# A change to a kernel

A Trainium2 kernel in Tile for eight cores. Each change is traced through the code before it is run; then its result is given, and at the end why.

## The inputs

From the reference program:

~~~python
kernel_name = 'mk_xattn_seq_d1_seqx_r4_30b351'
~~~

The reference program's inputs, by name, type and shape, before any split over the cores:

~~~text
x: bfloat16 [128, 128, 320]
ctx_2048: bfloat16 [128, 128, 512]
L0_xattn_to_q_w: bfloat16 [320, 320]
L0_xattn_to_k_w: bfloat16 [512, 320]
L0_xattn_to_v_w: bfloat16 [512, 320]
L0_xattn_to_k_object_w: bfloat16 [512, 320]
L0_xattn_to_v_object_w: bfloat16 [512, 320]
L0_xattn_to_k_others_w: bfloat16 [512, 320]
L0_xattn_to_v_others_w: bfloat16 [512, 320]
L0_xattn_to_k_ip_w: bfloat16 [512, 320]
L0_xattn_to_v_ip_w: bfloat16 [512, 320]
L0_xattn_to_out_w: bfloat16 [320, 320]
L0_xattn_to_out_b: bfloat16 [320]
~~~

## The kernel

This version passes the check below.

~~~python
from concourse import mybir, bass
from concourse.libnrt import get_dma_mask_from_physical, logical_to_physical_core_id, PhysicalAddress
from concourse.masks import make_identity
P = 128
BF = mybir.dt.bfloat16
F32 = mybir.dt.float32
AF = mybir.ActivationFunctionType
ALU = mybir.AluOpType
AX = mybir.AxisListType
NB, S, C, CA, H, D = 16, 128, 320, 512, 20, 16
SEGS = [(0, 77), (77, 81), (81, 85), (85, 128)]
PFX = "L0_xattn_to_"
WK = ["k_w", "k_object_w", "k_others_w", "k_ip_w"]
WV = ["v_w", "v_object_w", "v_others_w", "v_ip_w"]
NCHUNK = 8
PER = NB // NCHUNK
NLAND = 4
MANUAL = {mybir.EngineType.SP, mybir.EngineType.Pool}
def input_shard_spec():
    return {}
def kernel(tc, ins, outs):
    nc = tc.nc
    x, ctx = ins["x"], ins["ctx_2048"]
    out = outs[0]
    ov = out.rearrange("b q c -> q b c")
    w = {k[len(PFX):]: v for k, v in ins.items() if k.startswith(PFX)}
    NG = NB // 4
    with (
        tc.sbuf_pool(name="const", bufs=1) as const,
        tc.sbuf_pool(name="big", bufs=1) as big,
        tc.sbuf_pool(name="work", bufs=2) as work,
        tc.psum_pool(name="ps", bufs=2) as ps,
    ):
        wq = const.tile([P, 6, C], BF, name="wq")
        wkv = [const.tile([P, 4, 6 * P], BF, name=f"wkv{s}") for s in range(4)]
        wo = const.tile([P, 3, C], BF, name="wo")
        bias = const.tile([P, C], BF, name="bias")
        xTs = [big.tile([P, 5, 256], BF, name=f"xT{g}") for g in range(NG)]
        cTs = [big.tile([P, 4, 512], BF, name=f"cT{g}") for g in range(NG)]
        vaug = [big.tile([P, 4, 4, H, D + 1], BF, name=f"vaug{i}") for i in range(2)]
        st = [big.tile([P, 4, H, D + 1], BF, name=f"st{i}") for i in range(2)]
        mine = [big.tile([P, PER, C], BF, name=f"mine{j}") for j in range(NCHUNK)]
        land = [big.tile([P, 7, PER, C], BF, name=f"land{j}") for j in range(NLAND)]
        ident = const.tile([P, P], BF, name="ident")
        mk = const.tile([P, 4], F32, name="mk")
        me = const.tile([P, 1], F32, name="me")
        mo = const.tile([P, 1], F32, name="mo")
        spsum = ps.tile([P, 4, 512], F32, name="s", tag="s", bufs=1)
        pid = nc.sync.partition_id()
        def load_xT(g):
            src = x[bass.ds(pid * NB + 4 * g, 4)].rearrange("b (i t) c -> (b i) (t c)", t=2)
            nc.sync.dma_start_transpose(out=xTs[g][:], in_=src)
        def load_cT(g):
            nc.sync.dma_start_transpose(out=cTs[g][:], in_=ctx[bass.ds(pid * NB + 4 * g, 4)].rearrange("b s c -> (b s) c"))
        def load_xn(g):
            xn = work.tile([P, 4, C], BF, name="xn")
            nc.sync.dma_start(out=xn[:], in_=x[bass.ds(pid * NB + 4 * g, 4)].rearrange("b q c -> q b c"))
            return xn
        def load_k(eng, s):
            eng.dma_start(out=wkv[s][:, :, 0:C], in_=w[WK[s]].rearrange("(k p) c -> p k c", p=P))
        def load_v(eng, s):
            eng.dma_start(out=wkv[s][:, :, C:2 * C], in_=w[WV[s]].rearrange("(k p) c -> p k c", p=P))
        qw, ow = w["q_w"], w["out_w"]
        nc.scalar.dma_start(out=wq[:, 0:2, :], in_=qw[0:256].rearrange("(k p) c -> p k c", p=P))
        nc.scalar.dma_start(out=wq[0:64, 2, :], in_=qw[256:320])
        nc.scalar.dma_start(out=wq[64:128, 3, :], in_=qw[0:64])
        nc.scalar.dma_start(out=wq[:, 4:6, :], in_=qw[64:320].rearrange("(k p) c -> p k c", p=P))
        load_k(nc.scalar, 0)
        load_xT(0)
        load_cT(0)
        load_k(nc.scalar, 3)
        load_k(nc.scalar, 1)
        load_k(nc.scalar, 2)
        load_v(nc.scalar, 0)
        load_v(nc.sync, 3)
        load_v(nc.sync, 1)
        load_v(nc.sync, 2)
        nc.scalar.dma_start(out=wo[:, 0:2, :], in_=ow[0:256].rearrange("(k p) c -> p k c", p=P))
        nc.scalar.dma_start(out=wo[0:64, 2, :], in_=ow[256:320])
        nc.scalar.dma_start(out=wo[64:128, 2, :], in_=ow[256:320])
        nc.scalar.dma_start(out=bias[:], in_=w["out_b"][:].unsqueeze(0).to_broadcast([P, C]))
        for g in range(1, NG):
            load_xT(g)
            load_cT(g)
        nc.vector.memset(wq[64:128, 2, :], 0.0)
        nc.vector.memset(wq[0:64, 3, :], 0.0)
        nc.gpsimd.memset(mk[:], 1.0)
        nc.gpsimd.affine_select(out=mk[:], in_=mk[:], pattern=[[-32, 4]], compare_op=ALU.is_ge, fill=0.0, base=0, channel_multiplier=1)
        nc.gpsimd.affine_select(out=mk[:], in_=mk[:], pattern=[[32, 4]], compare_op=ALU.is_ge, fill=0.0, base=15, channel_multiplier=-1)
        nc.vector.tensor_reduce(out=me[:], in_=mk[:], axis=AX.X, op=ALU.add)
        nc.vector.tensor_scalar(mo[:], me[:], -1.0, 1.0, ALU.mult, ALU.add)
        make_identity(nc, ident[:])
        nc.vector.memset(vaug[0][:], 0.0)
        nc.vector.memset(st[0][:, :, :, D:D + 1], 1.0)
        nc.vector.memset(st[1][:, :, :, D:D + 1], 1.0)
        nc.gpsimd.memset(vaug[1][:], 0.0)
        for s in (0, 3, 1, 2):
            nc.gpsimd.tensor_copy(wkv[s][:, :, 704:768], wkv[s][:, :, 256:320])
        for s in (0, 3, 1, 2):
            nc.gpsimd.tensor_copy(wkv[s][:, :, 640:704], wkv[s][:, :, 320:384])
        def misc(shape, dt=F32):
            return ps.tile(shape, dt, name="m", tag="m")
        def proj(g, res):
            xT, cT = xTs[g], cTs[g]
            q = work.tile([P, 5, 256], BF, name="q")
            ke = work.tile([P, 5, 256], BF, name="ke")
            ko = work.tile([P, 5, 256], BF, name="ko")
            kr = work.tile([P, 3, 512], BF, name="kr")
            va, s1 = vaug[g % 2], st[g % 2]
            res[g] = (q, ke, ko, va)
            ks = {0: [(0, 0), (1, 1), (2, 2)], 1: [(3, 2), (4, 3), (5, 4)]}
            cv = cT[:].rearrange("p k (b s) -> p k b s", b=4)
            def kvproj(col, half=None):
                pk = misc([P, 4, 128])
                for s, (a, b) in enumerate(SEGS):
                    if half is None:
                        for k in range(4):
                            nc.tensor.matmul(pk[:, :, a:b], lhsT=wkv[s][:, k, col:col + 128], rhs=cv[:, k, :, a:b],
                                             start=k == 0, stop=k == 3)
                    else:
                        for z in range(2):
                            for k in range(4):
                                nc.tensor.matmul(pk[:, 2 * z:2 * z + 2, a:b], lhsT=wkv[s][:, k, half[z]:half[z] + 128],
                                                 rhs=cv[:, k, 2 * z:2 * z + 2, a:b], start=k == 0, stop=k == 3)
                return pk[:].rearrange("p b s -> p (b s)")
            for m in range(2):
                pq = misc([P, 512])
                for par in range(2):
                    for n, (kw, kx) in enumerate(ks[par]):
                        nc.tensor.matmul(pq[:, par * 256:par * 256 + 256], lhsT=wq[:, kw, m * 128:m * 128 + 128],
                                         rhs=xT[:, kx, :], start=n == 0, stop=n == 2)
                nc.vector.tensor_copy(q[:, 2 * m:2 * m + 2, :].rearrange("p z (b i t) -> p t (z b) i", b=2, t=2),
                                      pq[:].rearrange("p (t b i) -> p t b i", t=2, b=4))
                yield
            pq = misc([P, 256])
            for par in range(2):
                for n, (kw, kx) in enumerate(ks[par]):
                    for z in range(2):
                        nc.tensor.matmul(pq[64 * z:64 * z + 64, par * 128:par * 128 + 128], lhsT=wq[:, kw, 256:320],
                                         rhs=xT[:, kx, z * 128:z * 128 + 128], start=n == 0, stop=n == 2)
            nc.vector.tensor_copy(q[:, 4, :].rearrange("p (b i t) -> p t b i", b=2, t=2),
                                  pq[:].rearrange("p (t b i) -> p t b i", t=2, b=2))
            yield
            for m in range(2):
                pk = kvproj(128 * m)
                for dst, msk in ((ke, me), (ko, mo)):
                    nc.scalar.activation(dst[:, 2 * m:2 * m + 2, :].rearrange("p z f -> p (z f)"), pk, AF.Copy, scale=msk[:])
                yield
            pk = kvproj(256, (256, 640))
            nc.vector.tensor_scalar(ke[0:64, 4, :], pk[0:64, 0:256], me[0:64], None, ALU.mult)
            nc.scalar.activation(ko[0:64, 4, :], pk[0:64, 0:256], AF.Copy, scale=mo[0:64])
            nc.vector.tensor_scalar(ke[64:128, 4, :], pk[64:128, 256:512], me[64:128], None, ALU.mult)
            nc.scalar.activation(ko[64:128, 4, :], pk[64:128, 256:512], AF.Copy, scale=mo[64:128])
            nc.scalar.copy(kr[64:128, 0, 0:256], pk[64:128, 0:256])
            nc.scalar.copy(kr[0:64, 0, 256:512], pk[0:64, 256:512])
            yield
            for m in range(2):
                pk = kvproj(384 + 128 * m)
                nc.scalar.copy(kr[:, 1 + m], pk)
                yield
            for b in range(4):
                tv = misc([P, C], BF)
                rr = slice(64, 128) if b < 2 else slice(0, 64)
                nc.tensor.transpose(tv[:, 0:64], kr[rr, 0, b * 128:b * 128 + 128], ident[rr, rr])
                nc.tensor.transpose(tv[:, 64:192], kr[:, 1, b * 128:b * 128 + 128], ident[:])
                nc.tensor.transpose(tv[:, 192:320], kr[:, 2, b * 128:b * 128 + 128], ident[:])
                nc.vector.tensor_copy(s1[:, b, :, 0:D], tv[:].rearrange("p (h d) -> p h d", d=D))
                if b % 2:
                    if b == 3:
                        for s, (lo, hi) in enumerate(SEGS):
                            nc.sync.dma_start(out=va[lo:hi, :, s], in_=s1[lo:hi])
                    yield
        res, pts, xbs, ots, ons, tps = {}, {}, {}, {}, {}, {}
        def s_unit(i):
            p, u = divmod(i, 5)
            g, z = divmod(p, 2)
            q, ke, ko, va = res[g]
            sp = spsum[:, :, 256 * (i % 2):256 * (i % 2) + 256]
            for e, kk in enumerate((ke, ko)):
                for r in range(4):
                    rr = slice(32 * r, 32 * r + 32)
                    if u == 2:
                        row, c0 = 4, z * 128
                    else:
                        row, c0 = 2 * (u % 3 if u < 2 else u - 3) + (u > 2), z * 128
                    nc.tensor.matmul(sp[:, r, e * 128:e * 128 + 128], lhsT=kk[rr, row, c0:c0 + 128],
                                     rhs=q[rr, row, c0:c0 + 128], start=True, stop=True, tile_position=(32 * r, 0))
            pt = work.tile([P, 4, 256], BF, name="pt", bufs=6)
            nc.scalar.activation(pt[:], sp, AF.Exp, scale=0.25)
            pts[i] = pt
        def pv(p, n, gi):
            g, z = divmod(p, 2)
            b = z + 2 * n
            va = res[g][3]
            if gi == 0:
                ons[p, n] = (work.tile([P, 4, C], BF, name="on"), work.tile([P, 4 * H], F32, name="rl"))
            on, rl = ons[p, n]
            h0, nh = ((0, 7), (7, 7), (14, 6))[gi]
            o = ps.tile([P, 7, 4, D + 1], F32, name="o", tag="o")
            for j in range(nh):
                h = h0 + j
                if h < 16:
                    r, e = (h % 8) // 2, h % 2
                    pt = pts[5 * p + 3 * n + h // 8]
                else:
                    r, e = 2 * n + (h - 16) // 2, h % 2
                    pt = pts[5 * p + 2]
                nc.tensor.matmul(o[:, j], lhsT=pt[:, r, e * 128:e * 128 + 128], rhs=va[:, b, :, h, :], start=True, stop=True)
            rv = rl[:, 4 * h0:4 * (h0 + nh)].rearrange("p (h s) -> p h s", s=4)
            nc.vector.reciprocal(rv, o[:, 0:nh, :, D])
            nc.vector.tensor_tensor(on[:].rearrange("p s (h d) -> p h s d", d=D)[:, h0:h0 + nh],
                                    o[:, 0:nh, :, 0:D], rv.unsqueeze(3).to_broadcast([P, nh, 4, D]), ALU.mult)
            if gi == 2:
                t2 = work.tile([P, 2, C], BF, name="t2")
                nc.gpsimd.tensor_tensor(t2[:], on[:, 0:2], on[:, 2:4], ALU.add)
                os_ = work.tile([P, C], BF, name="os")
                nc.gpsimd.tensor_tensor(os_[:], t2[:, 0], t2[:, 1], ALU.add)
                ons[p, n] = os_
        def trans(p):
            tp = misc([P, 5, 128], BF)
            for n in range(2):
                os_ = ons[p, n]
                for m in range(2):
                    nc.tensor.transpose(tp[:, 2 * n + m], os_[:, m * 128:m * 128 + 128], ident[:])
                nc.tensor.transpose(tp[64 * n:64 * n + 64, 4], os_[:, 256:320], ident[:])
            ot = work.tile([P, 5, 128], BF, name="ot")
            nc.vector.tensor_copy(ot[:], tp[:])
            ots[p] = ot
        def oproj(p):
            g, z = divmod(p, 2)
            ot = ots[p]
            for n in range(2):
                po = misc([P, C])
                rr = slice(64 * n, 64 * n + 64)
                nc.tensor.matmul(po[:], lhsT=ot[:, 2 * n], rhs=wo[:, 0], start=True, stop=False)
                nc.tensor.matmul(po[:], lhsT=ot[:, 2 * n + 1], rhs=wo[:, 1], start=False, stop=False)
                nc.tensor.matmul(po[:], lhsT=ot[rr, 4], rhs=wo[rr, 2], start=False, stop=True)
                nc.vector.tensor_tensor(mine[p][:, n], po[:], xbs[g][1][:, z + 2 * n], ALU.add)
        def residual_load(g):
            xbs[g] = (load_xn(g), work.tile([P, 4, C], F32, name="xb"))
        def residual(g, z):
            xn, xb = xbs[g]
            nc.gpsimd.tensor_tensor(xb[:, z:z + 3:2], xn[:, z:z + 3:2], bias[:].unsqueeze(1).to_broadcast([P, 2, C]), ALU.add)
        def obatches(r, j):
            b0 = r * NB + 4 * (j // 2) + j % 2
            return ov[:, b0:b0 + 3:2, :]
        def oothers(j, n):
            return out.rearrange("(r b) q c -> q r b c", r=8)[:, 1:8, 4 * (j // 2) + j % 2 + 2 * n, :]
        def exchange(cc, j, first):
            l, sem = land[j % NLAND], cc.sems[j % NLAND]
            for arm in tc.SwitchCoreId([mybir.EngineType.Pool, mybir.EngineType.SP], n=256):
                r = arm.logical % 8
                if r == 0:
                    if first:
                        cc.wait_entry_barrier(synchronizes=[])
                    nc.sync.dma_start(out=obatches(0, j), in_=mine[j][:])
                    cc.wait_inc(sem, 80, acquire=[l[:]])
                    for n in range(2):
                        nc.sync.dma_start(out=oothers(j, n), in_=l[:, :, n])
                else:
                    ph = logical_to_physical_core_id(arm.logical - r, arm.pa.node_id, trn_type="TRN2")
                    pa = PhysicalAddress.from_phys(ph)
                    mask = get_dma_mask_from_physical(arm.pa.phys, ph)
                    cc.remote_dma(l[:, r - 1], mine[j][:], remote_sem=sem,
                                  pid=pa.pnc, routing_id=pa.rid, dma_engine_mask=mask)
        NP = 2 * NG
        todo = {}
        def at(i, f, *a):
            todo.setdefault(i, []).append((f, a))
        for p in range(NP):
            b = 5 * p
            for u in range(5):
                at(b + u, s_unit, b + u)
            for n, gi, k in ((0, 0, 2), (0, 1, 3), (0, 2, 4), (1, 0, 5), (1, 1, 6), (1, 2, 6)):
                at(b + k, pv, p, n, gi)
            at(b + 8, residual, p // 2, p % 2)
            at(b + 9, trans, p)
            at(b + 10, oproj, p)
        last = max(todo)
        for _ in proj(0, res):
            pass
        residual_load(0)
        def gather(cc, j, first):
            at(min(5 * j + 14, last), exchange, cc, j, first)
        feed = iter(())
        def run(lo, hi):
            nonlocal feed
            for i in range(lo, hi):
                if i % 10 == 0 and i // 10 + 1 < NG:
                    feed = proj(i // 10 + 1, res)
                    residual_load(i // 10 + 1)
                for f, a in todo.get(i, ()):
                    f(*a)
                next(feed, None)
        sched = tc.manual_schedule(engines=MANUAL)
        sched.__enter__()
        cut = 5 * 3 + 15
        run(0, 10)
        for g in range(NG):
            nc.gpsimd.tensor_copy(land[0][0:1, 0, 0, g:g + 1], xTs[g][0:1, 4, 0:1])
            nc.gpsimd.tensor_copy(land[0][0:1, 0, 1, g:g + 1], cTs[g][0:1, 3, 0:1])
        with tc.collective(replica_groups=[list(range(8))], shared_outs=[l[:] for l in land], sems=NLAND, alternate_barrier_sems=True) as cc:
            for j in range(NLAND):
                gather(cc, j, j == 0)
            run(10, cut)
        with tc.collective(replica_groups=[list(range(8))], shared_outs=[l[:] for l in land], sems=NLAND, alternate_barrier_sems=True) as cc:
            for j in range(NLAND, NCHUNK):
                gather(cc, j, j == NLAND)
            run(cut, last + 1)
        sched.__exit__(None, None, None)
~~~

## The check

Each version is built for the chip and then run in the instruction-level simulator with its race detector on. The run must end, and the outputs must be finite and agree with the reference within bounds. A version can fail by a data race, a semaphore race, a deadlock, NaN or inf, wrong values, a read of memory that it has not written, or a refusal by the build. The simulator fills memory that was never written with NaN and refuses most reads of bytes that still belong to an earlier tile. Tile gives a tile its slot at its first write; tiles of one tag take their slots in the order in which the code first writes them, while other ready work may be reordered; a deadlock over slots is found when the kernel is built. The race detector takes semaphore waits and drains, with what follows from them, as order. Queue order serves between TensorE's matmuls and transposes, except in the row-tile case below; on another engine it does not order a compute instruction's write after an earlier compute instruction's read, whatever the distance. It also counts as data races, when nothing orders them, two engines on one PSUM bank and 32-partition quadrant, reads included; two matmuls from different row tiles of one tiling mode into one bank and quadrant; and two Pool instructions in which different Q7 cores both read or both write the same 16 partitions, the cores being counted from each operand's start partition. A wait on an engine's compute instruction covers its earlier compute instructions. Most reads of SBUF or PSUM bytes last written under another tensor's name are refused, padding included.

## Change 1, to the kernel above

~~~diff
--- before.py
+++ after.py
@@ -15,6 +15,7 @@
 NCHUNK = 8
 PER = NB // NCHUNK
 NLAND = 4
+SEND, STORE = 12, 16
 MANUAL = {mybir.EngineType.SP, mybir.EngineType.Pool}
 def input_shard_spec():
     return {}
@@ -68,20 +69,16 @@
         load_k(nc.scalar, 0)
         load_xT(0)
         load_cT(0)
-        load_k(nc.scalar, 3)
-        load_k(nc.scalar, 1)
-        load_k(nc.scalar, 2)
-        load_v(nc.scalar, 0)
-        load_v(nc.sync, 3)
-        load_v(nc.sync, 1)
-        load_v(nc.sync, 2)
-        nc.scalar.dma_start(out=wo[:, 0:2, :], in_=ow[0:256].rearrange("(k p) c -> p k c", p=P))
-        nc.scalar.dma_start(out=wo[0:64, 2, :], in_=ow[256:320])
-        nc.scalar.dma_start(out=wo[64:128, 2, :], in_=ow[256:320])
-        nc.scalar.dma_start(out=bias[:], in_=w["out_b"][:].unsqueeze(0).to_broadcast([P, C]))
-        for g in range(1, NG):
-            load_xT(g)
-            load_cT(g)
+        for i in (3, 1, 2):
+            load_k(nc.sync, i)
+        for i in (0, 3, 1, 2):
+            load_v(nc.sync, i)
+        load_xT(1)
+        load_cT(1)
+        nc.sync.dma_start(out=wo[:, 0:2, :], in_=ow[0:256].rearrange("(k p) c -> p k c", p=P))
+        nc.sync.dma_start(out=wo[0:64, 2, :], in_=ow[256:320])
+        nc.sync.dma_start(out=wo[64:128, 2, :], in_=ow[256:320])
+        nc.sync.dma_start(out=bias[:], in_=w["out_b"][:].unsqueeze(0).to_broadcast([P, C]))
         nc.vector.memset(wq[64:128, 2, :], 0.0)
         nc.vector.memset(wq[0:64, 3, :], 0.0)
         nc.gpsimd.memset(mk[:], 1.0)
@@ -246,23 +243,27 @@
             return ov[:, b0:b0 + 3:2, :]
         def oothers(j, n):
             return out.rearrange("(r b) q c -> q r b c", r=8)[:, 1:8, 4 * (j // 2) + j % 2 + 2 * n, :]
-        def exchange(cc, j, first):
-            l, sem = land[j % NLAND], cc.sems[j % NLAND]
-            for arm in tc.SwitchCoreId([mybir.EngineType.Pool, mybir.EngineType.SP], n=256):
+        ENG = [mybir.EngineType.Pool, mybir.EngineType.SP]
+        def send(cc, j, first):
+            for arm in tc.SwitchCoreId(ENG, n=256):
                 r = arm.logical % 8
                 if r == 0:
                     if first:
                         cc.wait_entry_barrier(synchronizes=[])
                     nc.sync.dma_start(out=obatches(0, j), in_=mine[j][:])
-                    cc.wait_inc(sem, 80, acquire=[l[:]])
-                    for n in range(2):
-                        nc.sync.dma_start(out=oothers(j, n), in_=l[:, :, n])
                 else:
                     ph = logical_to_physical_core_id(arm.logical - r, arm.pa.node_id, trn_type="TRN2")
                     pa = PhysicalAddress.from_phys(ph)
                     mask = get_dma_mask_from_physical(arm.pa.phys, ph)
-                    cc.remote_dma(l[:, r - 1], mine[j][:], remote_sem=sem,
+                    cc.remote_dma(land[j % NLAND][:, r - 1], mine[j][:], remote_sem=cc.sems[j % NLAND],
                                   pid=pa.pnc, routing_id=pa.rid, dma_engine_mask=mask)
+        def store(cc, j):
+            l = land[j % NLAND]
+            for arm in tc.SwitchCoreId(ENG, n=256):
+                if arm.logical % 8 == 0:
+                    cc.wait_inc(cc.sems[j % NLAND], 80, acquire=[l[:]])
+                    for n in range(2):
+                        nc.sync.dma_start(out=oothers(j, n), in_=l[:, :, n])
         NP = 2 * NG
         todo = {}
         def at(i, f, *a):
@@ -277,24 +278,31 @@
             at(b + 9, trans, p)
             at(b + 10, oproj, p)
         last = max(todo)
+        sched = tc.manual_schedule(engines=MANUAL)
+        sched.__enter__()
         for _ in proj(0, res):
             pass
-        residual_load(0)
+        for g in range(2, NG):
+            load_xT(g)
+            load_cT(g)
+            residual_load(g - 2)
         def gather(cc, j, first):
-            at(min(5 * j + 14, last), exchange, cc, j, first)
+            at(min(5 * j + SEND, last), send, cc, j, first)
+            at(min(5 * j + STORE, last), store, cc, j)
         feed = iter(())
         def run(lo, hi):
             nonlocal feed
             for i in range(lo, hi):
                 if i % 10 == 0 and i // 10 + 1 < NG:
                     feed = proj(i // 10 + 1, res)
-                    residual_load(i // 10 + 1)
+                    if i:
+                        residual_load(i // 10 + 1)
+                n = {0: 4, 1: 3}.get(i % 10, 1) if i < 10 else 1
                 for f, a in todo.get(i, ()):
                     f(*a)
-                next(feed, None)
-        sched = tc.manual_schedule(engines=MANUAL)
-        sched.__enter__()
-        cut = 5 * 3 + 15
+                for _ in range(n):
+                    next(feed, None)
+        cut = 5 * (NLAND - 1) + STORE + 1
         run(0, 10)
         for g in range(NG):
             nc.gpsimd.tensor_copy(land[0][0:1, 0, 0, g:g + 1], xTs[g][0:1, 4, 0:1])
~~~

### Trace

1. Hunks in order.
 - `SEND, STORE = 12, 16` is new.
 - Weight, `wo` and `bias` loads move from the ACT queue to SP, and only `load_xT(1)`/`load_cT(1)` follow at once. This touches `wkv`, `wo`, `bias`, `xTs[1]`, `cTs[1]`.
 - `exchange` splits into `send` and `store`, each its own `SwitchCoreId` over Pool and SP. This touches `mine[j]`, `land[j % 4]`, `cc.sems[j % 4]`.
 - `manual_schedule` opens before `proj(0)`. The loads for g = 2, 3 and `residual_load(0)`, `(1)` follow it (tag `xn`).
 - `gather` uses 5j+12 and 5j+16.
 - `residual_load` is skipped at i = 0, the feed rate changes for i < 10, and `cut` becomes 32.

2. Are all weights still loaded? `load_k(nc.scalar, 0)` stays, and `(3, 1, 2)` adds the other three. `load_v` runs over `(0, 3, 1, 2)`. `wo` rows and both 64-row copies remain, and so does `bias`. The ranges match the removed lines, so every operand of `kvproj` and `oproj` has a writer.

3. Are all transposes still issued on one stream? g = 0 and 1 are loaded before the manual part, 2 and 3 inside it by `for g in range(2, NG)`, all through `nc.sync`. The Trainium skill says that transposes from two different queues corrupt each other; here there is only SP. Must they finish before remote writes? `nc.gpsimd.tensor_copy(land[0][0:1, 0, 0, g:g + 1], xTs[g][0:1, 4, 0:1])` still reads all four groups ahead of the collective.

4. Feed count. `proj` yields 3 times for q, 3 for the first keys, 2 for the further value parts and 2 in the last loop: 10 in all. With n = 4 at i = 0, 3 at i = 1 and 1 at i = 2, 3, 4, the sum is 10, so `proj(1)` ends at i = 4. It uses `vaug[1]`, `st[1]` and the second `q`/`ke`/`ko`/`kr` slots. `s_unit(10)` reads `res[1]` afterwards. `proj(2)` runs over i = 10 to 19, one step per trip as before, and `s_unit(20)` is the first to need it. Nothing breaks here.

5. Times of the exchange. `last` = 5·7+10 = 45. `oproj(j)` is at 5j+10.
 - Sends: 12, 17, 22, 27, then 32, 37, 42, 45.
 - Stores: 16, 21, 26, 31, then 36, 41, 45, 45.
 `run(10, 32)` covers up to `store(3)` at 31, and `send(4)` at 32 falls in the second collective. In `todo[45]`, `oproj(7)` precedes `store(6)`, `send(7)`, `store(7)`, because `gather` appends later. `mine[j]` is written before each send. `land[0]` is read by `store(0)` at 16, and its second use belongs to the next collective.

6. Does a wait lose its increment through the split? `cc.wait_inc(cc.sems[j % NLAND], 80, acquire=[l[:]])` keeps the value, and each semaphore serves one j per collective. The seven senders and their masks are unchanged. The mask sizes behind 80 are not printed, but the same remote transfers feed the same count. `send` keeps `wait_entry_barrier` for j = 0 and j = 4.

7. Slots of `xn`. The pool has `bufs=2`. `residual_load(0)` and `residual_load(1)` now both come before run; their first writes are the SP DMAs in `load_xn`. At i = 10 the code calls `residual_load(2)`, a third `xn`. Its SP DMA needs the slot of `xn(0)`. Who releases that? The readers are in `residual(g, z)`, placed by `at(b + 8, residual, p // 2, p % 2)`:
 - p = 0: i = 8, reading z = 0 of group 0
 - p = 1: i = 13, reading z = 1 of group 0
 So the SP DMA of i = 10 cannot get its slot until the Pool instruction of i = 13.

8. Was that harmless before? The exchange for j = 0 was at i = 14. Pool reached `residual(0, 1)` at 13 without needing anything that SP issued after i = 10. SP could stand at the load until then, and only afterwards did both enter the switch.

9. And now? `MANUAL` holds SP and Pool to code order.
 - SP: `residual_load(2)` DMA (i = 10), then the `send(0)` switch (i = 12).
 - Pool: the adds of `pv(1, 0, 2)` at i = 9 and `pv(1, 1, 2)` at i = 11, then the `send(0)` switch (i = 12), then `residual(0, 1)` (i = 13).
 The switch is one construct on both engines: `tc.SwitchCoreId(ENG, n=256)` with `ENG` naming Pool and SP. Control-flow blocks are scheduled as a discrete unit, so it cannot be placed until SP is past the load. The load waits for the slot, the slot waits for `residual(0, 1)`, that waits on Pool for the switch, and the switch waits on SP for the load. The cycle closes.

10. Can the order within i = 10 to 13 open the cycle? In `run`, `residual_load(i // 10 + 1)` is called at the head of trip 10, before `todo[10]`, so it precedes `send` at 12. `todo[12]` is a different trip from `todo[13]`, so list order cannot swap the send and the residual. Freedom to reorder belongs to PE, ACT and DVE, and neither party is there. Both `xn` slots are certainly held: `xn(1)` is read only at i = 18 and 23.

11. Does it recur? `residual_load(3)` at i = 20 needs `xn(1)`, whose last reader `residual(1, 1)` is at p = 3, i = 23. `send(1)` at 17 is before the load, but `store(1)` at 21 and `send(2)` at 22 are switches between load and reader. The same cycle forms there.

12. Other tags. `xb` is first written by Pool at `residual(g, 0)`: `xb(2)` at i = 28. `xb(0)` is last read by `oproj(1)` at 15. The `pt` distances are as before, and PSUM stays at 4 + 2 + 2 banks. New SBUF space is nil.

13. Weighing. Data, semaphore counts and indices hold. The one fault is the slot cycle between the SP load of trip 10 and the two-engine switch of trip 12, ahead of the Pool read of trip 13. It depends on no timing. Some doubt remains about how the unprinted switch is scheduled across its two engines. The forecast is a deadlock over the `xn` slot, found when the kernel is built.

Verdict before the run: it deadlocks (chance of passing: 17 in 100).

### Result

The version deadlocked.

~~~text
concourse.bass_interp.DeadlockException: Deadlock detected!
Tile xn_768 (needed by I-769, InstDMACopy from kernel.py::58) is waiting for a slot of tag 'xn' (without tag= or offset=, a tile's tag is its name) of pool 'work' (bufs=2); all of that tag's slots are held by xn_362, xn_367.
Tile m_1304 (needed by I-1305, InstMatmult from kernel.py::120) is waiting for a slot of tag 'm' (without tag= or offset=, a tile's tag is its name) of pool 'ps' (bufs=2); all of that tag's slots are held by m_1272, m_1277.
Tile on_1501 (needed by I-1512, InstTensorTensor from kernel.py::208) is waiting for a slot of tag 'on' (without tag= or offset=, a tile's tag is its name) of pool 'work' (bufs=2); all of that tag's slots are held by on_1282, on_866.
Tile o_1838 (needed by I-1839, InstMatmult from kernel.py::205) is waiting for a slot of tag 'o' (without tag= or offset=, a tile's tag is its name) of pool 'ps' (bufs=2); all of that tag's slots are held by o_1503, o_1799.
If the tiles on a line above must be live at the same time, raise bufs= for their tag or give some of them another tag.
Core 0, ins I-878, BassTileSwitchBlock from kernel.py::248 deadlocked waiting for instruction I-769, InstDMACopy from kernel.py::58 to start in instruction I-878
Core 0, ins I-1181, InstTensorTensor from kernel.py::240 deadlocked waiting for instruction I-878, BassTileSwitchBlock from kernel.py::248 to start in instruction I-1181
Core 0, ins I-1250, InstTensorTensor from kernel.py::212 deadlocked waiting for instruction I-1181, InstTensorTensor from kernel.py::240 to start in instruction I-1250
Core 0, ins I-1252, InstTensorTensor from kernel.py::214 deadlocked waiting for instruction I-1250, InstTensorTensor from kernel.py::212 to complete in instruction I-1252
Core 0, ins I-1276, InstTensorTensor from kernel.py::235 deadlocked waiting for instruction I-1181, InstTensorTensor from kernel.py::240 to complete in instruction I-1276
[cut]
~~~

## Trying a fix

Steps 7 and 9 found it: xn_768 for I-769 lacks a slot, xn_362 and xn_367 hold both, switch I-878 waits for I-769, and line 240's I-1181 waits for I-878. A third `xn` slot cures this and step 11's recurrence, keeping the early sends.

~~~diff
--- before.py
+++ after.py
@@ -55,5 +55,5 @@
             nc.sync.dma_start_transpose(out=cTs[g][:], in_=ctx[bass.ds(pid * NB + 4 * g, 4)].rearrange("b s c -> (b s) c"))
         def load_xn(g):
-            xn = work.tile([P, 4, C], BF, name="xn")
+            xn = work.tile([P, 4, C], BF, name="xn", bufs=3)
             nc.sync.dma_start(out=xn[:], in_=x[bass.ds(pid * NB + 4 * g, 4)].rearrange("b q c -> q b c"))
             return xn
~~~

The load at trip 10 takes the free third slot. The load at trip 20 takes the slot of group 0, whose last Pool read is at trip 13, before it in code order. SBUF grows by 2560 bytes per partition to about 195000, inside the roughly 208 KiB available. The `m`, `on` and `o` lines look like followers of the same stall. A fault in the split switches, hidden until now, is the remaining risk. Chance of passing: 85 in 100.

The patched version passed the check.

The run confirms that a third `xn` slot lets the build order loads, switches and adds; the patched version was not run on a chip. The patch cures the fault and keeps the early sends. It gives up 2560 bytes per partition for the slot; the printed tile shapes bear out the total of about 195000. The same line serves the load at trip 20, so no other place needs mending. The other hunks passed only together.

## Why change 1 failed

The deciding rule: under manual order, a switch over two engines is scheduled as one unit, so it must not stand between a load on one engine that still waits for a slot and the read on the other that frees it. This comes from the code and the message.

Before the change, the first switch came at trip 14, after the read at 13. For the load at 20, the switches at 19 and 24 lay outside the interval 20 to 23.

On a chip. The build stops while the instructions are being ordered, so no program exists and nothing reaches a chip.

The trace in hindsight. Steps 7 to 9 decided it. Step 1 is partly false: "Weight, `wo` and `bias` loads move from the ACT queue to SP". The value loads for 3, 1 and 2 were already on `nc.sync`, and the `wq` loads and `load_k(nc.scalar, 0)` stay on ACT. Nothing hangs on this. The other numbers recount correctly: ten yields, sends and stores, `last` = 45, `cut` = 32.

The doubt in step 13, about the unprinted switch, is settled by the message: the switch does wait for the load. Step 6 left the mask sizes behind 80 open; the patched version passed with that count unchanged. Step 11 named a second cycle, which the failing build did not report by itself. In the patched version it does not arise: the load at 20 takes a slot last read at 13, with no need of the read at 23.

To carry over. When a switch over two manually ordered engines is added or moved, or an instruction near it is, list each first write on one engine that waits for a slot freed by an instruction on the other. Check that no switch comes after that first write and before that freeing instruction in code order. A switch after both, or before both, is harmless here, and so is one between them when the freeing instruction comes first.
